# A change to a kernel

A Trainium2 kernel in raw Bass. Each change is traced through the code before it is run; then its result is given, and at the end why.

## The inputs

The reference program's inputs, by name, type and shape:

~~~text
x: float32 [6250, 128]
src: int32 [200000]
dst: int32 [200000]
edge_attr_64: float32 [200000, 64]
edge_type_40: int32 [200000]
edge_weight: float32 [200000]
L0_gnn_W: float32 [128, 128]
L0_gnn_attn_w: float32 [1, 256]
L0_gnn_rel_emb: float32 [40, 1]
L0_gnn_bias_w: float32 [128]
L1_gnn_W_l: float32 [128, 128]
L1_gnn_W_r: float32 [128, 128]
L2_gnn_W_rel1: float32 [128, 128]
L2_gnn_b_rel1: float32 [128]
L2_gnn_W_root1: float32 [128, 128]
L2_gnn_W_rel2: float32 [128, 128]
L2_gnn_b_rel2: float32 [128]
L2_gnn_W_root2: float32 [128, 128]
L2_gnn_W_rel3: float32 [128, 128]
L2_gnn_b_rel3: float32 [128]
L2_gnn_W_root3: float32 [128, 128]
L3_gnn_W1: float32 [64, 128]
L3_gnn_b1: float32 [128]
L3_gnn_W2: float32 [128, 128]
L3_gnn_b2: float32 [128]
L3_gnn_Wl: float32 [128, 128]
L3_gnn_bl: float32 [128]
~~~

## The kernel

This version passes the check below. Parts that the changes do not touch are left out, as marked.

~~~python
from contextlib import ExitStack
import concourse.bass as bass
import concourse.mybir as mybir
from concourse.alu_op_type import AluOpType as ALU
P = 128
F = 128
N_NODES = 6250
N_EDGES = 200000
N_RELS = 40
N_RBF = 64
NB = -(-N_NODES // P)
NP_ = NB * P
TILES = 8
GE = TILES * P
NG = -(-N_EDGES // GE)
EP = NG * GE
SLOTS = 4
TURNS = NG // SLOTS
PAD_NODE = NP_ - 1
assert NG % SLOTS == 0 and TURNS == NB and PAD_NODE >= N_NODES
HG = NG // 2
ZW = F + 4
# ... lines 23 to 29 left out
C_IDENT, C_TRI, C_ONES, C_NODE, C_GROUP = 0, P, 2 * P, 3 * P, 3 * P + NB
C_SPREAD = C_GROUP + 2
C_WIDTH = C_SPREAD + GE
# ... lines 33 to 39 left out
def build_program(nc, T, out):
    ctx = ExitStack()
    with ctx:
        def sb(name, shape, dt=f32):
            return ctx.enter_context(nc.sbuf_tensor(name, shape, dt))
        live = []
        def sem(name):
            live.append(nc.alloc_semaphore(name=name))
            return live[-1]
        def release_semaphores():
            with nc.Block() as block:
                @block.gpsimd
                def _(e):
                    nc.clear_and_free_semaphores(list(live))
                    e.drain()
            live.clear()
        def dram(name, shape, dt=f32):
            return nc.dram_tensor(name, shape, dt, kind="Internal").ap()
        consts = sb("consts", [P, C_SPREAD])
        ident = consts[:, C_IDENT:C_IDENT + P]
        tri = consts[:, C_TRI:C_TRI + P]
        ones = consts[:, C_ONES:C_ONES + P]
        node_id = consts[:, C_NODE:C_NODE + NB]
        group_at = consts[:, C_GROUP:C_GROUP + 2]
        spread = sb("spread", [PARTS * TILES, GE], bf16)
        ident_h = sb("ident_h", [P, P], bf16)
        iota = sb("iota", [P, NP_])
        names = ["L0_gnn_W", "L0_gnn_Wt", "L1_gnn_W_lt", "L1_gnn_W_rt", "L2_gnn_W_rel1t", "L2_gnn_W_root1t",
                 "L2_gnn_W_rel2t", "L2_gnn_W_root2t", "L2_gnn_W_rel3t", "L2_gnn_W_root3t",
                 "L3_gnn_W1d", "L3_gnn_W2", "L3_gnn_Wl"]
        W = {n: sb("w_" + n, [P, F + 2 if n == "L0_gnn_Wt" else F]) for n in names}
        attn = sb("attn", [P, 2])
        bias_names = ["L0_gnn_bias_w", "L2_gnn_b_rel1", "L2_gnn_b_rel2", "L2_gnn_b_rel3", "L3_gnn_b2", "L3_gnn_bl"]
        bias = {n: sb("b_" + n, [P, F]) for n in bias_names}
# ... lines 74 to 82 stand in the diff
        A = sb("A", [P, NB * ZW])
        H = sb("H", [P, NB * F])
        src_block, mask, cum, rel = (H[:, k * NG * TILES:(k + 1) * NG * TILES] for k in range(4))
        rows = sb("rows", [P, SLOTS, TILES, ZW])
        idx = sb("idx", [P, SLOTS, TILES], i32)
        onehot = sb("onehot", [P, TILES, P])
        onehot_t = sb("onehot_t", [P, GE])
        dst_bc = sb("dst_bc", [P, 2, GE], i32)
        table_dst = sb("table_dst", [1, 2 * NG], i32)
        table_src = sb("table_src", [1, 2 * NG], i32)
        small = sb("small", [P, 64])
        tot = sb("tot", [P, NB])
        base = sb("base", [P, NB])
        start_of = sb("start_of", [P, NB])
        end_of = sb("end_of", [P, NB])
        stats = sb("stats", [P, 6])
        mv = sb("mv", [P, NB, 2])
        rstd = sb("rstd", [P, NB])
# ... lines 101 to 108 stand in the diff
        z_table = dram("z_table", (NP_, ZW))
        x_tables = [dram(f"x_table{k}", (NP_, F)) for k in range(4)]
        sorted_rows = dram("sorted_rows", (EP, MW))
        range_dst = dram("range_dst", (NG, 2), i32)
        range_src = dram("range_src", (NG, 2), i32)
        s_small, s_edge, s_iota, s_w = sem("s_small"), sem("s_edge"), sem("s_iota"), sem("s_w")
        s_gd, s_rng, s_rng_out, s_rng_in = sem("s_gd"), sem("s_rng"), sem("s_rng_out"), sem("s_rng_in")
        n_w = [0]
        gd = onehot[:, :, :].rearrange("p a b -> p (a b)").bitcast(i32)
        with nc.Block() as block:
            @block.sync
            def _(e):
                e.dma_start(consts[:, :], T["consts"][:, 0:C_SPREAD]).then_inc(s_small, 16)
                e.dma_start(onehot_t[0:PARTS * TILES, :], T["consts"][0:PARTS * TILES, C_SPREAD:C_WIDTH]
                            ).then_inc(s_small, 16)
                e.dma_start(src_i[:, :], T["src_c"]).then_inc(s_edge, 16)
                e.dma_start(dst_bc[:, 0, 0:GE], T["dst_row"][0:P, :]).then_inc(s_gd, 16)
                e.dma_start(dst_bc[0:NG - P, 1, 0:GE], T["dst_row"][P:NG, :]).then_inc(s_gd, 16)
                e.dma_start(X[:, :].rearrange("p (b f) -> p b f", f=F),
                            T["x"].rearrange("(b p) f -> p b f", p=P)).then_inc(s_edge, 16)
                e.dma_start(weight[:, :], T["weight_c"]).then_inc(s_edge, 16)
                e.dma_start(iota[:, :], T["iota"].to_broadcast([P, NP_])).then_inc(s_iota, 16)
                e.wait_ge(s_rng, 1)
                e.dma_start(range_dst[0:P, :], small[:, 4:6].bitcast(i32)).then_inc(s_rng_out, 16)
                e.dma_start(range_dst[P:NG, :], small[0:NG - P, 6:8].bitcast(i32)).then_inc(s_rng_out, 16)
                e.wait_ge(s_rng_out, 32)
                e.dma_start(table_dst[:, :], range_dst.rearrange("(a g) c -> a (g c)", a=1)).then_inc(s_rng_in, 16)
# ... lines 136 to 138 left out
            def _(e):
                e.dma_start(dst_f[:, :].bitcast(i32), T["dst_c"]).then_inc(s_edge, 16)
                e.dma_start(type_f[:, :].bitcast(i32), T["type_c"]).then_inc(s_edge, 16)
                for n in names:
                    e.dma_start(W[n][:, 0:F], T[n]).then_inc(s_w, 16)
                    n_w[0] += 16
                e.dma_start(attn[:, :], T["attn"]).then_inc(s_w, 16)
                e.dma_start(b1_col[:, :], T["b1_col"]).then_inc(s_w, 16)
                e.dma_start(rel_row[:, :], T["rel_row"].to_broadcast([P, N_RELS])).then_inc(s_w, 16)
                n_w[0] += 48
                for n in bias_names:
                    e.dma_start(bias[n][:, :], T[n].to_broadcast([P, F])).then_inc(s_w, 16)
                    n_w[0] += 16
                e.wait_ge(s_w, n_w[0])
            @block.vector
            def _(e):
                e.memset(one_col[:, :], 1.0)
                e.memset(one_f[:, :], 1.0)
                e.wait_ge(s_small, 32)
                e.tensor_copy(ident_h[:, :], ident)
                e.tensor_copy(spread[:, :], onehot_t[0:PARTS * TILES, :])
                e.wait_ge(s_gd, 32)
                for c, rows_ in ((0, P), (1, NG - P)):
                    e.tensor_reduce(small[0:rows_, 2 * c:2 * c + 1], dst_bc[0:rows_, c, 0:GE], AX, ALU.min)
                    e.tensor_reduce(small[0:rows_, 2 * c + 1:2 * c + 2], dst_bc[0:rows_, c, 0:GE], AX, ALU.max)
                e.drain()
                for c, rows_ in ((0, P), (1, NG - P)):
# ... lines 166 to 171 left out
                for c, rows_ in ((0, P), (1, NG - P)):
                    ins = e.tensor_scalar(small[0:rows_, 4 + 2 * c:6 + 2 * c].bitcast(i32),
                                          small[0:rows_, 8 + 2 * c:10 + 2 * c].bitcast(i32), 7, None,
                                          ALU.arith_shift_right)
                ins.then_inc(s_rng, 1)
# ... lines 177 to 183 left out
        def node_products(tag, parts, w_out, finish, store=None):
            s_t, s_tc, s_o, s_f = sem(tag + "_t"), sem(tag + "_tc"), sem(tag + "_o"), sem(tag + "_f")
            k = len(parts)
            def run(block):
                @block.tensor
                def _(e):
                    def transposes(b):
                        if b >= 2:
                            e.wait_ge(s_tc, b - 1)
                        for n, (get, _) in enumerate(parts):
                            ins = e.matmul(wide[:, 512 * (b % 2) + n * P:512 * (b % 2) + (n + 1) * P], lhsT=get(b), rhs=ident,
                                           start=True, stop=True)
                        ins.then_inc(s_t, 1)
                    transposes(0)
                    for b in range(NB):
# ... lines 199 to 203 left out
                        for n, (_, w) in enumerate(parts):
                            ins = e.matmul(bank[2 + b % 2][:, 0:w_out], lhsT=tT[:, b % 2, n * P:(n + 1) * P],
                                           rhs=w[:, 0:w_out], start=(n == 0), stop=(n == k - 1))
                        ins.then_inc(s_o, 1)
                @block.scalar
                def _(e):
                    for b in range(NB):
                        e.wait_ge(s_t, b + 1)
                        if b >= 2:
                            e.wait_ge(s_o, b - 1)
                        e.copy(tT[:, b % 2, 0:k * P], wide[:, 512 * (b % 2):512 * (b % 2) + k * P]).then_inc(s_tc, 1)
                @block.vector
                def _(e):
                    for b in range(NB):
                        e.wait_ge(s_o, b + 1)
                        finish(e, b, bank[2 + b % 2])
                        e.drain().then_inc(s_f, 1)
                    if store:
                        store(e)
            return run
        def layernorm(tag, to):
            s_v, s_sd, s_y, s_st = sem(tag + "_v"), sem(tag + "_sd"), sem(tag + "_y"), sem(tag + "_st")
            with nc.Block() as block:
                @block.vector
                def _(e):
                    for b in range(NB):
                        e.bn_stats(stats[:, :], Xv[:, b, :])
                        e.drain()
                        e.bn_aggr(mv[:, b, :], stats[:, :])
                        e.drain()
                    e.tensor_scalar(rstd[:, :], mv[:, :, 1], EPS, None, ALU.add).then_inc(s_v, 1)
                    e.wait_ge(s_sd, 1)
                    e.reciprocal(rstd[:, :], rstd[:, :])
                    e.drain()
                    for b in range(NB):
                        e.tensor_scalar(Xv[:, b, :], Xv[:, b, :], mv[:, b, 0:1], rstd[:, b:b + 1],
                                        ALU.subtract, ALU.mult)
                    e.drain().then_inc(s_y, 1)
                @block.scalar
                def _(e):
                    e.wait_ge(s_v, 1)
                    e.activation(rstd[:, :], rstd[:, :], ACT.Sqrt).then_inc(s_sd, 1)
                @block.sync
                def _(e):
                    e.wait_ge(s_y, 1)
                    if to is not None:
                        store_nodes(e, to, Xv, s_st)
# ... lines 251 to 259 left out
        def range_registers(e, tag):
            return e.alloc_register(tag + "_first"), e.alloc_register(tag + "_end")
        def block_range(e, table, g, regs):
            e.load(list(regs), table[0:1, bass.ds(2 * g, 2)])
            return (e.snap(regs[0], min_val=0, max_val=NB - 1), e.snap(regs[1], min_val=1, max_val=NB))
# ... lines 265 to 269 left out
        def mark(e, s):
            e.matmul(bank[7][0:1, 0:1], lhsT=one_col[:, 0:1], rhs=one_col[:, 0:1], start=True, stop=True).then_inc(s, 1)
        def pe_sums(e, lo, hi, half_ready, half_done, group_rows, width, c):
            with e.Fori(lo, hi):
                e.reg_add(c, c, 1)
                for h in range(2):
                    e.wait_ge(half_ready[h], c)
                    for t in range(4 * h, 4 * h + 4):
                        ins = e.matmul(bank[2 + h][:, 0:width], lhsT=onehot[:, t, :], rhs=group_rows[:, t, 0:width],
                                       start=(t == 4 * h), stop=(t == 4 * h + 3))
                    ins.then_inc(half_done[h], 1)
# ... lines 281 to 290 left out
        def dve_sums_begin(e, tag, half_done, width):
# ... lines 292 to 295 left out
            for h in range(2):
                e.sem_inc(half_done[h], 1)
# ... lines 298 to 300 left out
        def dve_sums(e, lo, hi, half_ready, half_done, ids_of, c, last_b, width, scale=None):
            with e.Fori(lo, hi) as b:
                e.reg_add(c, c, 1)
                before = e.snap(last_b)
                for h in range(2):
                    e.wait_ge(half_done[h], c)
                    e.sem_inc(note["dve"], 1)
# ... lines 308 to 315 left out
        def dve_sums_end(e, half_done, c, last_b, width, scaled=False):
            before = e.snap(last_b)
            e.reg_add(c, c, 1)
            for h in range(2):
                e.wait_ge(half_done[h], c)
                e.sem_inc(note["dve"], 1)
                add_half(e, h, before, width, scaled)
                e.drain()
        def counter(e, name, first=0):
            c = e.alloc_register(name)
            e.reg_mov(c, first)
            return c
        def gathers(tag, table, width, s_free):
            s_idx = sem(tag + "_idx")
            s_rows = [sem(f"{tag}_rows{s}") for s in range(SLOTS)]
            def run(block):
                @block.gpsimd
                def _(e):
                    with e.Fori(0, TURNS) as i:
                        for s in range(SLOTS):
                            e.wait_ge(s_free[s], i + 1)
                            e.tensor_copy(idx[:, s, :], src_i[:, bass.ds(i * (SLOTS * TILES) + s * TILES, TILES)]
                                          ).then_inc(s_idx, 1)
                            e.wait_ge(s_idx, i * SLOTS + (s + 1))
                            e.sem_inc(note["pool"], 1)
                            for t in range(TILES):
                                e.indirect_dma_start(
                                    out=rows[:, s, t, 0:width], out_offset=None, in_=table,
                                    in_offset=bass.IndirectOffsetOnAxis(ap=idx[:, s, t:t + 1], axis=0),
                                ).then_inc(s_rows[s], 16)
# ... lines 346 to 353 left out
        note = {n: nc.alloc_semaphore(name="note_" + n) for n in ("dve", "pe", "act", "pool")}
        s_wa, s_wc, s_zst = sem("l0_wa"), sem("l0_wc"), sem("l0_zst")
        W0 = W["L0_gnn_Wt"]
        with nc.Block() as block:
            @block.tensor
            def _(e):
                e.matmul(bank[7][:, 0:2], lhsT=W["L0_gnn_W"][:, :], rhs=attn[:, :], start=True, stop=True
                         ).then_inc(s_wa, 1)
            @block.vector
            def _(e):
                e.wait_ge(s_wa, 1)
                e.tensor_copy(W0[:, F:F + 2], bank[7][:, 0:2]).then_inc(s_wc, 1)
                e.wait_ge(s_wc, 1)
# ... lines 367 to 385 left out
        s_parts = sem("l0_parts")
        rest = sb("rest", [P, NB])
        with nc.Block() as block:
            @block.vector
            def _(e):
# ... lines 391 to 411 left out
            def _(e):
                e.wait_ge(s_parts, 1)
                store_nodes(e, z_table, Z, s_zst)
        away = sb("away", [P, GE])
        onehot_th = onehot_t[:, 0:GE // 2].bitcast(bf16)
        hid = sb("hid", [P, GE])
# ... lines 418 to 436 left out
        s_bcf = [sem(f"l0_bcf{k}") for k in range(2)]
        s_ot, s_away, s_away_free, s_picked, s_turned, s_brought, s_sbc, s_q, s_look, s_ee, s_num, s_w_, s_scaled = (
            sem("l0_" + n) for n in ("ot", "away", "away_free", "picked", "turned", "brought", "sbc", "q", "look", "ee", "num", "w", "scaled"))
        half_ready, half_done = ([sem(f"l0_{n}{h}") for h in range(2)] for n in ("ready_half", "done_half"))
        look = bank[4][:, 0:6 * TILES]
        with nc.Block() as block:
            run_gather(block)
            @block.sync
            def _(e):
                load_dst_bc(e, s_bcf, s_bc)
            @block.scalar
            def _(e):
# ... lines 449 to 472 left out
                with e.Fori(0, TURNS) as i:
                    for s in range(SLOTS):
# ... lines 475 to 478 left out
                        with e.Fori(lo, hi) as b:
                            e.wait_ge(s_ot, c)
                            e.wait_ge(s_look, c)
                            e.reg_add(c, c, 1)
                            e.wait_ge(s_away_free, c)
                            e.sem_inc(note["act"], 1)
                            e.activation(away[:, :], dst_bc[:, k, :], ACT.Square, scale=FAR,
                                         bias=far_node[:, bass.ds(b, 1)]).then_inc(s_away, 1)
                            e.wait_ge(s_away, c)
                            e.sem_inc(note["act"], 1)
                            ins = e.activation(onehot_th, away[:, :], ACT.Relu, scale=-1.0, bias=one_f[:, 0:1])
                            ins.then_inc(s_ot, 1)
                        e.drain().then_inc(s_bcf[k], 1)
# ... lines 492 to 502 left out
                        e.sem_inc(note["act"], 1)
# ... lines 504 to 508 left out
            def _(e):
                c = counter(e, "l0_pe_looks", 1)
                c2 = counter(e, "l0_pe_pairs")
                regs = range_registers(e, "l0_pe")
# ... lines 513 to 515 left out
                before = e.alloc_register("l0_pe2_before")
                e.reg_mov(before, 0)
                def spread_s(g):
                    e.wait_ge(s_picked, g + 1)
                    e.sem_inc(note["pe"], 1)
# ... lines 521 to 523 left out
                    e.sem_inc(note["pe"], 1)
                    for t in range(TILES):
                        ins = e.matmul(wide[:, t * P:(t + 1) * P],
                                       lhsT=spread[:, t * P:(t + 1) * P], rhs=s_src_t[:, :], start=True, stop=True)
                    ins.then_inc(s_sbc, 1)
                def sums(g, s):
                    lo, hi = same_range(e, regs2)
                    e.wait_ge(s_scaled, g + 1)
                    e.sem_inc(note["pe"], 1)
                    pe_sums(e, lo, hi, half_ready, half_done, rows[:, s, :, :], MW, c2)
                    mark(e, s_free[s])
                for s in range(SLOTS):
                    e.sem_inc(s_free[s], 1)
                spread_s(0)
                with e.Fori(0, TURNS) as i:
                    for s in range(SLOTS):
                        g = i * SLOTS + s
                        lo, hi = block_range(e, table_dst, g, regs)
                        with e.Fori(lo, hi):
                            e.reg_add(c, c, 1)
                            e.wait_ge(s_ot, c)
                            e.wait_ge(s_q, c)
                            e.sem_inc(note["pe"], 1)
                            for t in range(TILES):
                                ins = e.matmul(look[:, 6 * t:6 * t + 6], lhsT=onehot_th[:, t * P:(t + 1) * P],
                                               rhs=q[:, :], start=True, stop=True)
                            ins.then_inc(s_look, 1)
# ... lines 551 to 564 left out
            def _(e):
# ... lines 566 to 571 left out
                regs = range_registers(e, "l0_dve")
# ... lines 573 to 575 left out
                before = e.alloc_register("l0_dve2_before")
                e.reg_mov(before, 0)
                def sums(g, k):
                    lo, hi = same_range(e, regs2)
# ... lines 580 to 582 left out
                with e.Fori(0, TURNS) as i:
                    for s in range(SLOTS):
                        g, k = i * SLOTS + s, s % 2
                        lo, hi = block_range(e, table_dst, g, regs)
                        e.memset(look_sum[:, :], 0.0)
                        with e.Fori(lo, hi) as b:
# ... lines 589 to 595 left out
                            e.sem_inc(note["dve"], 1)
# ... lines 597 to 609 left out
                            e.tensor_tensor(q[:, 5:6], m_now[:, 1:2], q[:, 4:5], ALU.subtract).then_inc(s_q, 1)
# ... lines 611 to 615 left out
                            e.wait_ge(s_look, c)
                            e.sem_inc(note["dve"], 1)
# ... lines 618 to 627 left out
                        e.tensor_tensor(e_edge[:, :], e_edge[:, :], look_all[:, :, 1], ALU.subtract).then_inc(s_ee, 1)
# ... lines 629 to 635 left out
                        e.sem_inc(note["dve"], 1)
# ... lines 637 to 644 left out
        with nc.Block() as block:
            @block.vector
            def _(e):
                e.tensor_scalar(rden[:, :], A0[:, :, F], TINY, None, ALU.max)
                e.drain()
                e.reciprocal(rden[:, :], rden[:, :])
                e.drain()
                for b in range(NB):
                    e.scalar_tensor_tensor(out=Xv[:, b, :], in0=A0[:, b, 0:F], scalar=rden[:, b:b + 1],
                                           in1=Xv[:, b, :], op0=ALU.mult, op1=ALU.add)
                e.drain()
                e.tensor_tensor(Xv, Xv, bias["L0_gnn_bias_w"][:, :].unsqueeze(1).to_broadcast([P, NB, F]), ALU.add)
                e.memset(rows[:, :, :, F], 1.0)
                e.drain()
        layernorm("l0n", x_tables[0])
        release_semaphores()
        def sum_pass(tag, table, weighted, extra):
            width = F if weighted else MW
            s_free = [sem(f"{tag}_free{s}") for s in range(SLOTS)]
            run_gather, s_rows = gathers(tag, table, F, s_free)
            s_ready = [sem(f"{tag}_ready{s}") for s in range(SLOTS)]
            half_ready, half_done = ([sem(f"{tag}_{n}{h}") for h in range(2)] for n in ("ready_half", "done_half"))
            with nc.Block() as block:
                run_gather(block)
                if weighted:
                    @block.scalar
                    def _(e):
                        with e.Fori(0, TURNS) as i:
                            for s in range(SLOTS):
                                e.wait_ge(s_rows[s], (i + 1) * 16 * TILES)
                                e.sem_inc(note["act"], 1)
                                for t in range(TILES):
                                    ins = e.activation(
                                        rows[:, s, t, 0:F], rows[:, s, t, 0:F], ACT.Copy,
                                        scale=weight[:, bass.ds(i * (SLOTS * TILES) + (s * TILES + t), 1)])
                                ins.then_inc(s_ready[s], 1)
                @block.tensor
                def _(e):
                    c = counter(e, tag + "_pe_pairs")
                    regs = range_registers(e, tag + "_pe")
                    for s in range(SLOTS):
                        e.sem_inc(s_free[s], 1)
                    with e.Fori(0, TURNS) as i:
                        for s in range(SLOTS):
                            lo, hi = block_range(e, table_dst, i * SLOTS + s, regs)
# ... lines 690 to 693 left out
                            e.sem_inc(note["pe"], 1)
# ... lines 695 to 697 left out
                def _(e):
                    c, last_b = dve_sums_begin(e, tag, half_done, width)
                    regs = range_registers(e, tag + "_dve")
                    with e.Fori(0, TURNS) as i:
                        if extra:
                            extra(e, i)
                        for s in range(SLOTS):
                            g = i * SLOTS + s
                            lo, hi = block_range(e, table_dst, g, regs)
                            dve_sums(e, lo, hi, half_ready, half_done,
                                     lambda h: dst_f[:, bass.ds(g * TILES + 4 * h, 4)].unsqueeze(2), c, last_b, width)
                    dve_sums_end(e, half_done, c, last_b, width)
# ... lines 710 to 722 left out
        s_tot, s_ps, s_base, s_ro, s_ri = sem("so_tot"), sem("so_ps"), sem("so_base"), sem("so_ro"), sem("so_ri")
        with nc.Block() as block:
            @block.tensor
            def _(e):
                e.matmul(bank[4][:, 0:NB], lhsT=tri, rhs=tot[:, :], start=True, stop=True)
                e.matmul(bank[5][:, 0:NB], lhsT=ones, rhs=tot[:, :], start=True, stop=True).then_inc(s_ps, 1)
            @block.vector
            def _(e):
# ... lines 731 to 738 left out
                for c in range(2):
# ... lines 740 to 744 left out
                    e.tensor_reduce(small[:, 25 + 2 * c:26 + 2 * c], mask[:, 0:NB], AX, ALU.add)
                    e.drain()
                    ins = e.tensor_copy(small[:, 28 + 2 * c:30 + 2 * c].bitcast(i32), small[:, 24 + 2 * c:26 + 2 * c])
# ... lines 748 to 750 left out
            def _(e):
                e.wait_ge(s_base, 1)
                for c in range(2):
                    e.dma_start(range_src[c * HG:(c + 1) * HG, :], small[0:HG, 28 + 2 * c:30 + 2 * c].bitcast(i32)
                                ).then_inc(s_ro, 16)
                e.wait_ge(s_ro, 32)
                e.dma_start(table_src[:, :], range_src.rearrange("(a g) c -> a (g c)", a=1)).then_inc(s_ri, 16)
                e.wait_ge(s_ri, 16)
        A1 = A_(MW)
        with nc.Block() as block:
            @block.vector
            def _(e):
                e.tensor_scalar(rden[:, :], A1[:, :, F], 1.0, None, ALU.max)
                e.drain()
                e.reciprocal(rden[:, :], rden[:, :])
                e.drain()
                for b in range(NB):
                    e.tensor_scalar(A1[:, b, 0:F], A1[:, b, 0:F], rden[:, b:b + 1], None, ALU.mult)
                e.drain()
        def add_to_x(e, b, ps):
            e.tensor_tensor(Xv[:, b, :], Xv[:, b, :], ps[:, 0:F], ALU.add)
        run = node_products("l1d", [(lambda b: A1[:, b, 0:F], W["L1_gnn_W_lt"]), (lambda b: Xv[:, b, :], W["L1_gnn_W_rt"])],
                            F, add_to_x)
        with nc.Block() as block:
# ... lines 775 to 778 left out
        Hv = H[:, :].rearrange("p (b f) -> p b f", f=F)
        for k in range(3):
            sum_pass(f"l2{k}", x_tables[1 + k] if k < 2 else x_tables[3], True, place_bucket if k == 0 else None)
            b_row = bias[f"L2_gnn_b_rel{k + 1}"]
            def finish_conv(e, b, ps, k=k, b_row=b_row):
                if k < 2:
                    e.tensor_tensor(Hv[:, b, :], ps[:, 0:F], b_row[:, :], ALU.add)
                    e.drain()
                    e.tensor_scalar(Hv[:, b, :], Hv[:, b, :], 0.0, None, ALU.max)
                else:
                    e.tensor_tensor(Xv[:, b, :], Xv[:, b, :], ps[:, 0:F], ALU.add)
                    e.drain()
                    e.tensor_tensor(Xv[:, b, :], Xv[:, b, :], b_row[:, :], ALU.add)
            own = Xv if k == 0 else Hv
            run = node_products(f"l2d{k}", [(lambda b: A2[:, b, :], W[f"L2_gnn_W_rel{k + 1}t"]),
                                            (lambda b, own=own: own[:, b, :], W[f"L2_gnn_W_root{k + 1}t"])],
                                F, finish_conv)
            with nc.Block() as block:
                run(block)
            if k < 2:
                s_hst = sem(f"l2_hst{k}")
                with nc.Block() as block:
                    @block.sync
                    def _(e):
# ... lines 803 to 810 stand in the diff
            run(block)
            @block.gpsimd
            def _(e):
                e.tensor_scalar(pos[:, :], pos[:, :], -1.0, None, ALU.add).then_inc(s_pos, 1)
# ... lines 815 to 828 stand in the diff
            def _(e):
                with e.Fori(0, TURNS) as i:
                    for s in range(SLOTS):
                        k = s % 2
                        e.wait_ge(s_bcf[k], i * 2 + (s // 2 + 1))
                        e.dma_start(dst_bc[:, k, :], T["dst_row"][bass.ds(i * SLOTS + s, 1), :].to_broadcast([P, GE])
                                    ).then_inc(s_bc[k], 16)
                        e.wait_ge(s_atf[k], i * 2 + (s // 2 + 1))
                        e.dma_start(attr[:, k, :], T["attr_t"][bass.ds(i * SLOTS + s, 1), :, :].rearrange(
# ... lines 838 to 921 stand in the diff
                    for s in range(SLOTS):
                        e.wait_ge(s_msg, i * SLOTS + (s + 1))
                        e.tensor_copy(idx[:, s, :], pos_i[:, bass.ds(i * (SLOTS * TILES) + s * TILES, TILES)]
                                      ).then_inc(s_idx, 1)
                        e.wait_ge(s_idx, i * SLOTS + (s + 1))
                        e.sem_inc(s_nt, 1)
                        for t in range(TILES):
                            e.indirect_dma_start(
                                out=sorted_rows, out_offset=bass.IndirectOffsetOnAxis(ap=idx[:, s, t:t + 1], axis=0),
                                in_=rows[:, s, t, 0:MW], in_offset=None).then_inc(s_scat[s], 16)
                for s in range(SLOTS):
                    e.wait_ge(s_scat[s], TURNS * 16 * TILES)
        s_in = [sem(f"l3_in{s}") for s in range(SLOTS)]
        s_inf = [sem(f"l3_inf{s}") for s in range(SLOTS)]
        half_ready, half_done = ([sem(f"l3b_{n}{h}") for h in range(2)] for n in ("ready_half", "done_half"))
        msgs = [rows[:, s, :, :].rearrange("p t w -> p (t w)")[:, 0:TILES * MW] for s in range(SLOTS)]
        sorted_v = sorted_rows.rearrange("(g p t) w -> g p (t w)", p=P, t=TILES)
        with nc.Block() as block:
            @block.sync
            def _(e):
                with e.Fori(0, TURNS) as i:
                    for s in range(SLOTS):
                        e.wait_ge(s_inf[s], i + 1)
                        e.dma_start(msgs[s], sorted_v[bass.ds(i * SLOTS + s, 1), :, :].rearrange("a p n -> (a p) n")
                                    ).then_inc(s_in[s], 16)
            @block.tensor
            def _(e):
                c = counter(e, "l3b_pe_pairs")
                regs = range_registers(e, "l3b_pe")
                for s in range(SLOTS):
                    e.sem_inc(s_inf[s], 1)
                with e.Fori(0, TURNS) as i:
                    for s in range(SLOTS):
                        lo, hi = block_range(e, table_src, i * SLOTS + s, regs)
                        e.wait_ge(s_in[s], (i + 1) * 16)
                        e.sem_inc(note["pe"], 1)
                        pe_sums(e, lo, hi, half_ready, half_done, msgs[s].rearrange("p (t w) -> p t w", w=MW), F, c)
                        mark(e, s_inf[s])
            @block.vector
            def _(e):
                c, last_b = dve_sums_begin(e, "l3b", half_done, F)
                regs = range_registers(e, "l3b_dve")
                with e.Fori(0, TURNS) as i:
                    for s in range(SLOTS):
                        lo, hi = block_range(e, table_src, i * SLOTS + s, regs)
                        e.wait_ge(s_in[s], (i + 1) * 16)
                        e.sem_inc(note["dve"], 1)
                        mv_ = msgs[s].rearrange("p (t w) -> p t w", w=MW)
                        dve_sums(e, lo, hi, half_ready, half_done, lambda h: mv_[:, 4 * h:4 * h + 4, F:F + 1], c, last_b, F)
                dve_sums_end(e, half_done, c, last_b, F)
                e.tensor_tensor(X[:, :], X[:, :], A[:, 0:NB * F], ALU.add)
                e.drain()
        layernorm("l3n", out)
def kernel(**inputs):
# ... lines 976 to 986 left out
    attr = padded(a["edge_attr_64"], EP, 0).reshape(NG, P, TILES, N_RBF)
# ... lines 988 to 1030 left out
~~~

## The check

Each version is built for the chip and then run in the instruction-level simulator with its race detector on. The run must end, and the outputs must be finite and agree with the reference within bounds. A version can fail by a data race, a semaphore race, a deadlock, NaN or inf, wrong values, a read of memory that it has not written, or a refusal by the build. The simulator fills memory that was never written with NaN and refuses most reads of bytes that still belong to an earlier tile.

## Change 1, to the kernel above

~~~diff
--- before.py
+++ after.py
@@ -74,9 +74,9 @@
         b1_col = sb("b1_col", [P, 1])
         rel_row = sb("rel_row", [P, N_RELS])
         src_i = sb("src_i", [P, NG * TILES], i32)
-        dst_f = sb("dst_f", [P, NG * TILES])
+        dst_weight = sb("dst_weight", [P, 2 * NG * TILES])
+        dst_f, weight = dst_weight[:, 0:NG * TILES], dst_weight[:, NG * TILES:2 * NG * TILES]
         type_f = sb("type_f", [P, NG * TILES])
-        weight = sb("weight", [P, NG * TILES])
         pos = type_f
         pos_i = sb("pos_i", [P, NG * TILES], i32)
         X = sb("X", [P, NB * F])
@@ -101,8 +101,9 @@
         tT = sb("tT", [P, 2, 2 * P])
         one_f = sb("one_f", [P, 1])
         one_col = sb("one_col", [P, 1], bf16)
-        wide = ctx.enter_context(nc.psum_tensor("wide", [P, GE], f32))
-        bank = [None, None] + [ctx.enter_context(nc.psum_tensor(f"bank{k}", [P, 512], f32)) for k in range(2, 8)]
+        wide, wide2, wide4 = (ctx.enter_context(nc.psum_tensor(n, [P, GE], f32)) for n in ("wide", "wide2", "wide4"))
+        bank = [w[:, h * 512:(h + 1) * 512] for w in (wide, wide2, wide4) for h in range(2)]
+        bank += [ctx.enter_context(nc.psum_tensor(f"bank{k}", [P, 512], f32)) for k in (6, 7)]
         def A_(w):
             return A[:, 0:NB * w].rearrange("p (b f) -> p b f", f=w)
         Xv = X[:, :].rearrange("p (b f) -> p b f", f=F)
@@ -803,8 +804,23 @@
                         store_nodes(e, x_tables[2 + k], Hv, s_hst)
         layernorm("l2n", None)
         release_semaphores()
+        h_high, h_middle = (H[:, :].bitcast(bf16)[:, k * NB * F:(k + 1) * NB * F] for k in range(2))
+        h_low = dst_weight[:, :].bitcast(bf16)
+        h_parts = (h_high, h_middle, h_low)
+        SPLIT = 7
+        assert NB % SPLIT == 0 and 2 * NG * TILES * 2 == NB * F
         def finish_h(e, b, ps):
-            e.tensor_tensor(Hv[:, b, :], ps[:, 0:F], bias["L3_gnn_bl"][:, :], ALU.add)
+            e.tensor_tensor(A[:, b * F:(b + 1) * F], ps[:, 0:F], bias["L3_gnn_bl"][:, :], ALU.add)
+            if b % SPLIT == SPLIT - 1:
+                c = slice((b + 1 - SPLIT) * F, (b + 1) * F)
+                e.drain()
+                e.tensor_copy(h_high[:, c], A[:, c])
+                e.drain()
+                e.tensor_tensor(A[:, c], A[:, c], h_high[:, c], ALU.subtract)
+                e.drain()
+                e.tensor_copy(h_middle[:, c], A[:, c])
+                e.drain()
+                e.tensor_tensor(h_low[:, c], A[:, c], h_middle[:, c], ALU.subtract)
         s_pos = sem("s_pos")
         run = node_products("l3h", [(lambda b: Xv[:, b, :], W["L3_gnn_Wl"])], F, finish_h)
         with nc.Block() as block:
@@ -815,14 +831,37 @@
                 e.wait_ge(s_pos, 1)
                 e.tensor_copy(pos_i[:, :], pos[:, :]).then_inc(s_pos, 1)
                 e.wait_ge(s_pos, 2)
+        b2_rows = sb("b2_rows", [P, 4 * F], bf16)
+        ones_h = sb("ones_h", [P, P], bf16)
+        zero_h = sb("zero_h", [P, P], bf16)
+        with nc.Block() as block:
+            @block.vector
+            def _(e):
+                b2 = bias["L3_gnn_b2"]
+                part, left, picked = onehot_t[:, 0:F // 2].bitcast(bf16), onehot_t[:, F:2 * F], onehot_t[:, 2 * F:3 * F]
+                e.memset(ones_h[:, :], 1.0)
+                e.memset(zero_h[:, :], 0.0)
+                e.tensor_copy(left, b2[:, :])
+                e.memset(picked, 0.0)
+                e.drain()
+                for k in range(3):
+                    e.tensor_copy(part, left)
+                    e.drain()
+                    e.scalar_tensor_tensor(out=picked, in0=part, scalar=ident[:, k:k + 1], in1=picked,
+                                           op0=ALU.mult, op1=ALU.add)
+                    e.tensor_tensor(left, left, part, ALU.subtract)
+                    e.drain()
+                for t in range(4):
+                    e.tensor_copy(b2_rows[:, t * F:(t + 1) * F], picked)
+                e.drain()
         attr = onehot[:, :, :].rearrange("p (k t) n -> p k (t n)", k=2)
-        h_edge = away
+        filters, h_dst = wide2, wide4
         s_bc = [sem(f"l3_bc{k}") for k in range(2)]
         s_bcf = [sem(f"l3_bcf{k}") for k in range(2)]
         s_at = [sem(f"l3_at{k}") for k in range(2)]
         s_atf = [sem(f"l3_atf{k}") for k in range(2)]
-        s_msg, s_mm1, s_hid, s_mm2, s_wf, s_ot, s_g, s_idx, s_nt = (
-            sem("l3_" + n) for n in ("msg", "mm1", "hid", "mm2", "wf", "ot", "g", "idx", "nt"))
+        s_msg, s_mm1, s_hid, s_mm2, s_read, s_ot, s_look, s_idx, s_nt = (
+            sem("l3_" + n) for n in ("msg", "mm1", "hid", "mm2", "read", "ot", "look", "idx", "nt"))
         s_scat = [sem(f"l3_scat{s}") for s in range(SLOTS)]
         with nc.Block() as block:
             @block.sync
@@ -838,84 +877,108 @@
                             "a p n -> (a p) n")).then_inc(s_at[k], 16)
             @block.tensor
             def _(e):
-                c = counter(e, "l3_pe_pairs")
+                c = counter(e, "l3_pe_looks", 1)
                 regs = range_registers(e, "l3_pe")
+                def hidden(i, s):
+                    k = s % 2
+                    e.wait_ge(s_at[k], (i * 2 + (s // 2 + 1)) * 16)
+                    e.sem_inc(s_nt, 1)
+                    for h in range(2):
+                        r = slice(h * N_RBF, (h + 1) * N_RBF)
+                        ins = e.matmul(wide[:, h * 512:(h + 1) * 512], lhsT=W["L3_gnn_W1d"][r, 0:F], rhs=attr[r, k, :],
+                                       start=True, stop=True)
+                    ins.then_inc(s_mm1, 1)
+                    mark(e, s_atf[k])
+                def lookup(b, first):
+                    e.reg_add(c, c, 1)
+                    e.wait_ge(s_ot, c)
+                    e.sem_inc(s_nt, 1)
+                    for t in range(TILES):
+                        for k, part in enumerate(h_parts):
+                            ins = e.matmul(h_dst[:, t * P:(t + 1) * P], lhsT=onehot_th[:, t * P:(t + 1) * P],
+                                           rhs=part[:, bass.ds(b * F, F)], start=(first and k == 0 and t % 4 == 0), stop=False)
+                    ins.then_inc(s_look, 1)
                 for k in range(2):
                     e.sem_inc(s_atf[k], 1)
+                hidden(0, 0)
+                with e.Fori(0, TURNS) as i:
+                    for s in range(SLOTS):
+                        g = i * SLOTS + s
+                        lo, hi = block_range(e, table_dst, g, regs)
+                        e.wait_ge(s_read, g + 1)
+                        e.sem_inc(s_nt, 1)
+                        lookup(lo, True)
+                        with e.Fori(lo + 1, hi) as b:
+                            lookup(b, False)
+                        for h in range(2):
+                            e.matmul(h_dst[:, h * 512:h * 512 + 1], lhsT=zero_h[0:1, :], rhs=one_col[0:1, :],
+                                     start=False, stop=True)
+                        for h in range(2):
+                            e.matmul(filters[:, h * 512:(h + 1) * 512], lhsT=ones_h[0:3, :], rhs=b2_rows[0:3, :],
+                                     start=True, stop=False)
+                        e.wait_ge(s_hid, g + 1)
+                        e.sem_inc(s_nt, 1)
+                        for t in range(TILES):
+                            ins = e.matmul(filters[:, t * P:(t + 1) * P], lhsT=hid[:, t * P:(t + 1) * P],
+                                           rhs=W["L3_gnn_W2"][:, :], start=False, stop=(t % 4 == 3))
+                        ins.then_inc(s_mm2, 1)
+                        if s < SLOTS - 1:
+                            hidden(i, s + 1)
+                        else:
+                            with e.If(i < TURNS - 1):
+                                hidden(i + 1, 0)
+            @block.scalar
+            def _(e):
+                with e.Fori(0, NG) as g:
+                    e.wait_ge(s_mm1, g + 1)
+                    e.sem_inc(note["act"], 1)
+                    e.activation(hid[:, :], wide[:, :], ACT.Relu, bias=b1_col[:, 0:1]).then_inc(s_hid, 1)
+            @block.vector
+            def _(e):
+                c = counter(e, "l3_dve_looks", 1)
+                regs = range_registers(e, "l3_dve")
+                before = e.alloc_register("l3_dve_before")
+                e.reg_mov(before, 0)
+                def onehot_of(b, k):
+                    e.wait_ge(s_look, c)
+                    e.reg_add(c, c, 1)
+                    e.sem_inc(s_nt, 1)
+                    e.tensor_scalar(onehot_th, dst_bc[:, k, :], node_id[:, bass.ds(b, 1)], None, ALU.is_equal
+                                    ).then_inc(s_ot, 1)
+                def messages(i, s):
+                    g = i * SLOTS + s
+                    e.wait_ge(s_mm2, g + 1)
+                    with e.If(i > 0):
+                        e.wait_ge(s_scat[s], i * (16 * TILES))
+                        e.sem_inc(s_nt, 1)
+                    e.sem_inc(s_nt, 1)
+                    h_sb = away
+                    e.tensor_copy(h_sb[:, :], h_dst[:, :])
+                    e.drain()
+                    e.tensor_tensor(rows[:, s, :, 0:F], filters[:, :].rearrange("p (t f) -> p t f", f=F),
+                                    h_sb[:, :].rearrange("p (t f) -> p t f", f=F), ALU.mult).then_inc(s_read, 1)
+                    e.tensor_copy(rows[:, s, :, F], src_i[:, bass.ds(g * TILES, TILES)]).then_inc(s_msg, 1)
+                for k in range(2):
+                    e.sem_inc(s_bcf[k], 1)
+                for first in (s_read, s_look, s_ot):
+                    e.sem_inc(first, 1)
                 with e.Fori(0, TURNS) as i:
                     for s in range(SLOTS):
                         g, k = i * SLOTS + s, s % 2
                         lo, hi = block_range(e, table_dst, g, regs)
-                        e.wait_ge(s_at[k], (i * 2 + (s // 2 + 1)) * 16)
-                        e.sem_inc(s_nt, 1)
-                        for h in range(2):
-                            r = slice(h * N_RBF, (h + 1) * N_RBF)
-                            ins = e.matmul(wide[:, h * 512:(h + 1) * 512], lhsT=W["L3_gnn_W1d"][r, 0:F], rhs=attr[r, k, :],
-                                           start=True, stop=True)
-                        ins.then_inc(s_mm1, 1)
-                        e.wait_ge(s_hid, g + 1)
-                        e.sem_inc(s_nt, 1)
-                        e.drain().then_inc(s_atf[k], 1)
-                        e.wait_ge(s_wf, g + 1)
-                        e.sem_inc(s_nt, 1)
-                        for t in range(TILES):
-                            ins = e.matmul(bank[2 + t // 4][:, (t % 4) * P:(t % 4 + 1) * P],
-                                           lhsT=hid[:, t * P:(t + 1) * P], rhs=W["L3_gnn_W2"][:, :],
-                                           start=True, stop=True)
-                        ins.then_inc(s_mm2, 1)
-                        with e.Fori(lo, hi) as b:
-                            e.reg_add(c, c, 1)
-                            e.wait_ge(s_ot, c)
-                            e.sem_inc(s_nt, 1)
-                            for t in range(TILES):
-                                ins = e.matmul(bank[4 + t // 4][:, (t % 4) * P:(t % 4 + 1) * P],
-                                               lhsT=onehot_t[:, t * P:(t + 1) * P], rhs=H[:, bass.ds(b * F, F)],
-                                               start=True, stop=True)
-                            ins.then_inc(s_g, 1)
-            @block.scalar
-            def _(e):
-                with e.Fori(0, NG) as g:
-                    e.wait_ge(s_mm1, g + 1)
-                    for h in range(2):
-                        ins = e.activation(hid[:, h * 512:(h + 1) * 512], wide[:, h * 512:(h + 1) * 512], ACT.Relu, bias=b1_col[:, 0:1])
-                    ins.then_inc(s_hid, 1)
-            @block.vector
-            def _(e):
-                c = counter(e, "l3_dve_pairs")
-                regs = range_registers(e, "l3_dve")
-                for k in range(2):
-                    e.sem_inc(s_bcf[k], 1)
-                e.sem_inc(s_wf, 1)
-                with e.Fori(0, TURNS) as i:
-                    for s in range(SLOTS):
-                        g, k = i * SLOTS + s, s % 2
-                        lo, hi = block_range(e, table_dst, g, regs)
-                        e.memset(h_edge[:, :], 0.0)
                         e.wait_ge(s_bc[k], (i * 2 + (s // 2 + 1)) * 16)
                         e.sem_inc(s_nt, 1)
-                        with e.Fori(lo, hi) as b:
-                            e.reg_add(c, c, 1)
-                            e.tensor_scalar(onehot_t[:, :], dst_bc[:, k, :], node_id[:, bass.ds(b, 1)], None, ALU.is_equal)
-                            e.drain().then_inc(s_ot, 1)
-                            e.wait_ge(s_g, c)
-                            for h in range(2):
-                                r = slice(h * 512, (h + 1) * 512)
-                                e.tensor_tensor(h_edge[:, r], h_edge[:, r], bank[4 + h][:, :], ALU.add)
-                            e.drain()
+                        onehot_of(lo, k)
+                        if s:
+                            messages(i, s - 1)
+                        else:
+                            with e.If(i > 0):
+                                messages(e.snap(before, min_val=0, max_val=TURNS - 1), SLOTS - 1)
+                        with e.Fori(lo + 1, hi) as b:
+                            onehot_of(b, k)
                         e.drain().then_inc(s_bcf[k], 1)
-                        with e.If(i > 0):
-                            e.wait_ge(s_scat[s], i * (16 * TILES))
-                            e.sem_inc(s_nt, 1)
-                        e.wait_ge(s_mm2, g + 1)
-                        for h in range(2):
-                            e.tensor_tensor(rows[:, s, 4 * h:4 * h + 4, 0:F],
-                                            bank[2 + h][:, :].rearrange("p (t f) -> p t f", f=F),
-                                            bias["L3_gnn_b2"][:, :].unsqueeze(1).to_broadcast([P, 4, F]), ALU.add)
-                        e.tensor_copy(rows[:, s, :, F], src_i[:, bass.ds(g * TILES, TILES)])
-                        e.drain().then_inc(s_wf, 1)
-                        e.tensor_tensor(rows[:, s, :, 0:F], rows[:, s, :, 0:F],
-                                        h_edge[:, :].rearrange("p (t f) -> p t f", f=F), ALU.mult)
-                        e.drain().then_inc(s_msg, 1)
+                    e.reg_mov(before, i)
+                messages(e.snap(before, min_val=0, max_val=TURNS - 1), SLOTS - 1)
             @block.gpsimd
             def _(e):
                 with e.Fori(0, TURNS) as i:
~~~

### Trace

1. The hunks in the diff's order.
- `dst_f` and `weight` become the two halves of `dst_weight` `[P, 3136]`.
- PSUM becomes `wide`, `wide2`, `wide4` (two banks each) plus banks 6 and 7. `bank[0..5]` are slices.
- `finish_h` writes `A`, then splits it into bf16 `h_high`, `h_middle` (in `H`) and `h_low` (in `dst_weight`).
- A new vector block fills `b2_rows`, `ones_h`, `zero_h`, using `onehot_t` as scratch. `h_edge`, `s_wf`, `s_g` go; `s_read`, `s_look` come.
- PE gets `hidden`, `lookup`, closing matmuls and a bias matmul. ACT uses one activation. DVE is pipelined one group behind through `messages`.

2. Sizes. NB = 49, NG = 196, TURNS = 49. `2 * NG * TILES * 2` = 6272 = 49·128, and 49 % 7 = 0, so both asserts hold. `H` as bf16 has 12544 columns, two parts of 6272. SBUF grows by 1024 + 256 + 256 bytes. The visible tensors come to about 191 KiB of some 208 KiB and the names that are unseen look small. PSUM is 2+2+2+1+1 = 8 banks, as before, and each `bank[k]` is exactly one 2 KiB bank.

3. Is anything live overwritten by the split? `weight` is last read in the weighted `sum_pass`, and `dst_f` in the same passes. `l3h` reads `Xv` only; its gpsimd part uses `pos = type_f`, a separate tensor. The last pass, `l3b`, takes ids from `msgs`. `A` is free after the `l2d2` products. `l3b` sums into `A` after `dve_sums_begin`; its lines 292 to 295 are left out, but `A` already held old sums at that point. The live ranges do not overlap.

4. Split order at b = 6: the add into `A`, drain, copy to `h_high`, drain, subtract in place, drain, copy to `h_middle`, drain, subtract into `h_low`; the drain in `node_products` ends it. The last chunk, b = 48, covers columns 5376 to 6272. Each read-after-write has a drain. Three bf16 parts carry about 24 bits, so the values stay near fp32.

5. Bias rows. `part` is bytes 0 to 255 of `onehot_t`, `left` starts at byte 512, `picked` at 1024: disjoint. For k = 0, 1, 2, `picked` gains `part * ident[:, k]`, so partition k keeps part k. Between iterations there is a drain. Then `ones_h[0:3]` against `b2_rows[0:3]` gives the sum of the three rows, b2 repeated four times over 512 columns. Operands are bf16, K = 3, one bank per matmul. All three tensors are written before the block ends.

6. Do the written-bits in `h_dst` come out right? For t = 0, k = 0 `start` is true: the bank's bits clear and columns 0:128 are overwritten. k = 1, 2 add. For t = 1, k = 0 `start` is false with clear bits, so it overwrites. t = 4 does for the second bank what t = 0 does for the first. The PSUM page of the Trainium skill states this rule: a matmul without the first flag overwrites where the bit is clear, and the clear covers the whole bank. Later `lookup(b, False)` adds. The closing matmul adds 0·1 to one column with `stop=True`. In `filters` the bias matmul sets all 512 bits, so the hid matmuls add. The same page gives the last flag no effect, so closing on one column does no harm to the data.

7. First trips of the handshake. DVE raises `s_read`, `s_look`, `s_ot` to 1. `onehot_of(lo)` waits `s_look` ≥ 1, c becomes 2, and `s_ot` becomes 2. PE `lookup` raises c to 2, waits `s_ot` ≥ 2, and makes `s_look` 2. The next one-hot waits `s_look` ≥ 2, so no reader is left on `onehot_th`. Of `s_look`'s two incrementers, DVE's precedes its `s_ot` increments, and PE's needs `s_ot` ≥ 2: ordered.

8. Does the one-group lag deadlock? For g = 1, DVE makes `onehot_of(lo)` after group 0's last lookup, then `messages(0, 0)` waits `s_mm2` ≥ 1. PE reaches mm2(0) without needing group 1. It then runs `hidden(0, 1)`, which needs only attr slot 1, loaded after the initial `s_bcf[1]` and `s_atf[1]` credits. Then it waits `s_read` ≥ 2, supplied by `messages(0, 0)`. For g = 2, sync needs `s_bcf[0]` ≥ 2, given at the end of DVE's group 0, and `s_atf[0]` ≥ 2, given by the mark of hidden(0). No cycle appears.

9. Middle and last trips. At turn 20, s = 0, `before` is 19, so `messages(19, 3)` waits `s_mm2` ≥ 80 and `s_scat[3]` ≥ 19·128, which turn 18 supplies. At turn 48 `If(i < TURNS - 1)` skips `hidden`. After the loop `before` = 48, and `s_mm2` ≥ 196 is met by the 196th group. Sync's and gpsimd's totals match.

10. PSUM conflicts. `messages(g-1)` reads `h_dst` and `filters`, banks 2 to 5. PE after mm2(g-1) touches only banks 0, 1 and 7 until `s_read` ≥ g+1. That increment sits on the multiply, after the copy of `h_dst` and a drain. ACT reads banks 0 and 1 after `s_mm1`; the next `hidden` follows the PE wait on `s_hid` ≥ g+1. The multiply has one PSUM input and one SBUF input, which is legal. The activation and the copy span two banks; the errata page of the Trainium skill allows a multi-bank read.

11. `hid` reuse: ACT for g+1 waits `s_mm1` from hidden(g+1), issued after mm2(g). The TensorE page says matmuls complete in program order, so mm2(g) has finished reading. The mark freeing `attr` rests on the same order.

12. `s_msg` now sits on the `src_i` copy and not on a drain. Can the scatter read unfinished products? The multiply is the earlier instruction on the same VectorE queue, strict FIFO, and the copy completes behind it; then gpsimd still runs its `idx` copy before the scatter. The skill's stale-read warning concerns a next DVE op reading the result, and none does here. `away` is rewritten only by the next `messages`, after several instructions and its waits.

13. `Fori(lo + 1, hi)` often has an empty range, since a group may lie in one block. Both engines use the same bounds, so counts stay equal. How the builder treats an empty loop, or the bound 49 on `lo + 1`, is not shown; nothing printed makes it a fault.

14. No printed line leads to a failure. The riskiest access is the rewrite of `h_dst` and `filters` while DVE may still read them, closed by `e.wait_ge(s_read, g + 1)`. What remains open is the empty loop, the unclosed columns of an accumulation group, and the `s_msg` order. A pass is expected.

Verdict before the run: it passes the check (chance of passing: 77 in 100).

### Result

The version was refused by the build.

~~~text
AssertionError: register address 0x27d00 for H decodes to partition 0, byte 25088 of its row (128 partitions x 25088 bytes at 0x21b00): outside the tile (a partition offset encoded as tile base + flat offset lands here)
~~~

## Trying a fix

The message puts the address 0x27d00 exactly 25088 bytes (0x6200) past 0x21b00, where `H` starts: the end of its 25088-byte row. `h_middle` starts at byte 12544 of `H`, and block `b` lies `b * 256` bytes further. Only b = 49 gives 25088; blocks end at 48. The new line `with e.Fori(lo + 1, hi) as b:` starts at 49 when lo = 48 and hi = 49. An empty loop therefore likely still enters its body, or admits its start value in a bounds test; the message does not tell which. At b = 49 `h_high` would still land inside `H`, and VectorE's `node_id` would silently read column `C_GROUP`. Both loops need `b` kept below `hi`. `Fori(lo, hi)`, never empty, with a test inside skips the block already handled.

~~~diff
--- before.py
+++ after.py
@@ -909,6 +909,7 @@
                         e.sem_inc(s_nt, 1)
                         lookup(lo, True)
-                        with e.Fori(lo + 1, hi) as b:
-                            lookup(b, False)
+                        with e.Fori(lo, hi) as b:
+                            with e.If(b > lo):
+                                lookup(b, False)
                         for h in range(2):
                             e.matmul(h_dst[:, h * 512:h * 512 + 1], lhsT=zero_h[0:1, :], rhs=one_col[0:1, :],
@@ -975,6 +976,7 @@
                             with e.If(i > 0):
                                 messages(e.snap(before, min_val=0, max_val=TURNS - 1), SLOTS - 1)
-                        with e.Fori(lo + 1, hi) as b:
-                            onehot_of(b, k)
+                        with e.Fori(lo, hi) as b:
+                            with e.If(b > lo):
+                                onehot_of(b, k)
                         e.drain().then_inc(s_bcf[k], 1)
                     e.reg_mov(before, i)
~~~

Now `b` runs from `lo` to `hi - 1`, at most 48, so `h_middle` ends inside `H`. The test skips only b = `lo`, on both engines, so `s_ot`, `s_look` and both counters still advance equally. The early one-hot and the lagging `messages` stay. The new risk is a comparison of two register values, while the printed tests compare with constants. A fault hidden behind the refusal, in PSUM groups or semaphore order, may also show. A pass is more likely. Chance of passing: 72 in 100.

The patched version passed the check.

The run confirms that holding `b` below `hi` cures the fault for the check; the patched version was not run on a chip. The try offers two readings. "never empty" also rests on range tables whose making is partly left out. How `Fori` runs an empty loop is not printed. If it tests before its first trip, the old loop would never have used 49, and the patch changes what the build can bound, not which blocks are looked up. Given up is a plain loop: each group's first trip is now an idle test. The lag stays. The vector hunk was not run alone, so its need is not proven.

## Why change 1 failed

The deciding rule is that a register address must stay inside the tile's row. The message names only the address and the row. `block_range` snaps `lo` with `max_val=NB - 1`, so a loop that starts at `lo + 1` can start at NB itself, although only an empty loop starts there. Before the change `with e.Fori(lo, hi) as b` kept `rhs=H[:, bass.ds(b * F, F)]` inside the row: its start could not exceed the last block.

On a chip. The build refuses this version, so no program exists and nothing reaches a chip.

The trace in hindsight. Step 13 met the place and let it go: "How the builder treats an empty loop, or the bound 49 on `lo + 1`, is not shown; nothing printed makes it a fault." It had the 49 but never multiplied it into the operand. The printed lines sufficed to find the address, though not to tell how the build treats an empty loop: `max_val=NB - 1` on `lo`, `bass.ds(b * F, F)`, and the slices `k * NB * F:(k + 1) * NB * F`. `h_low`, whose row in `dst_weight` is 12544 bytes, would also start at its row's end.

Step 6 checked `lookup(b, False)` for the written-bits alone, without the range of its moving operand. Step 14 opened with "No printed line leads to a failure", which is false: `rhs=part[:, bass.ds(b * F, F)]` under the new loop does. It then listed the empty loop as open, yet forecast a pass.

To carry over. When a loop's first trip is peeled off and the start becomes `lo + 1`, carry the declared maximum of `lo` through every register-indexed operand in the body, in bytes of the row, even where the loop would be empty.
